# Expert stage: a small Pool-engine instruction placed ahead of each indirect gather and scatter

A Trainium2 kernel in raw Bass, reviewed for correctness before it was run.

## The reference

~~~python
import numpy as np
import jax
import jax.numpy as jnp
def _softmax(x, axis=-1):
    return jax.nn.softmax(x, axis=axis)
def _gelu(x):
    return jax.nn.gelu(x, approximate=True)
def _silu(x):
    return jax.nn.silu(x)
def _sigmoid(x):
    return jax.nn.sigmoid(x)
def _layernorm(x, axis=-1, eps=1e-05):
    m = jnp.mean(x, axis=axis, keepdims=True)
    v = jnp.var(x, axis=axis, keepdims=True)
    return (x - m) / jnp.sqrt(v + eps)
def _scatter_add(tgt, idx, src, axis=0):
    return tgt.at[idx].add(src)
def _segment_sum(src, seg, n):
    return jax.ops.segment_sum(src, seg, n)
kernel_name = 'mk_adaln_d1_jaxref_r4_151434'
def setup_inputs(seed: int=0):
    np.random.seed(seed)
    _w = jnp.asarray
    def _L0_attn_setup():
        import jax, jax.numpy as jnp
        import numpy as np
        import math
        B, S, DIM, HEADS = (2, 512, 256, 16)
        def _alibi_slopes(n_heads):
            def pow2_slopes(n):
                start = 2 ** (-2 ** (-(math.log2(n) - 3)))
                return [start * start ** i for i in range(n)]
            if math.log2(n_heads).is_integer():
                slopes = pow2_slopes(n_heads)
            else:
                closest = 2 ** math.floor(math.log2(n_heads))
                slopes = pow2_slopes(closest)
                slopes += pow2_slopes(2 * closest)[0::2][:n_heads - closest]
            return np.asarray(slopes, dtype=np.float32).reshape(n_heads, 1, 1)
        key = jax.random.key(seed)
        k1, k2, k3 = jax.random.split(key, 3)
        x = jax.random.normal(k1, (B, S, DIM), dtype=jnp.float32)
        W_qkv = jax.random.normal(k2, (3 * DIM, DIM), dtype=jnp.float32) * 0.02
        W_o = jax.random.normal(k3, (DIM, DIM), dtype=jnp.float32) * 0.02
        return {'x': x, 'W_qkv': W_qkv, 'W_o': W_o}
    _L0_attn_in = _L0_attn_setup()
    def _L0_ffn_setup():
        import jax, jax.numpy as jnp
        import numpy as np
        D_MODEL = 256
        D_HIDDEN = 1024
        N_EXPERTS = 8
        B, S = (2, 512)
        key = jax.random.key(seed)
        ks = jax.random.split(key, 4)
        sd = 1.0 / np.sqrt(D_MODEL)
        sh = 1.0 / np.sqrt(D_HIDDEN)
        return {'x': jax.random.normal(ks[0], (B, S, D_MODEL), dtype=jnp.float32), 'Wg': jax.random.normal(ks[1], (D_MODEL, N_EXPERTS), dtype=jnp.float32) * sd, 'bg': jnp.zeros((N_EXPERTS,), dtype=jnp.float32), 'W1': jax.random.normal(ks[2], (N_EXPERTS, D_MODEL, D_HIDDEN), dtype=jnp.float32) * sd, 'b1': jnp.zeros((N_EXPERTS, D_HIDDEN), dtype=jnp.float32), 'W2': jax.random.normal(ks[3], (N_EXPERTS, D_HIDDEN, D_MODEL), dtype=jnp.float32) * sh, 'b2': jnp.zeros((N_EXPERTS, D_MODEL), dtype=jnp.float32)}
    _L0_ffn_in = _L0_ffn_setup()
    _L0_c = _w((lambda *s: np.random.randn(*s).astype(np.float32) * 0.05)(2, 256))
    _L0_wmod = _w((lambda *s: np.random.randn(*s).astype(np.float32) * 0.05)(256, 6 * 256) * 256 ** (-0.5))
    _d = {'L0_attn_x': _L0_attn_in['x'], 'L0_attn_W_qkv': _L0_attn_in['W_qkv'], 'L0_attn_W_o': _L0_attn_in['W_o'], 'L0_ffn_Wg': _L0_ffn_in['Wg'], 'L0_ffn_bg': _L0_ffn_in['bg'], 'L0_ffn_W1': _L0_ffn_in['W1'], 'L0_ffn_b1': _L0_ffn_in['b1'], 'L0_ffn_W2': _L0_ffn_in['W2'], 'L0_ffn_b2': _L0_ffn_in['b2'], 'L0_c': _L0_c, 'L0_wmod': _L0_wmod}
    _x0 = _d['L0_attn_x']
    _d['L0_attn_x'] = jax.random.normal(jax.random.fold_in(jax.random.key(seed), 1), (2, 2048, 256), dtype=_x0.dtype)
    del _x0
    return _d
def reference(L0_attn_x, L0_attn_W_qkv, L0_attn_W_o, L0_ffn_Wg, L0_ffn_bg, L0_ffn_W1, L0_ffn_b1, L0_ffn_W2, L0_ffn_b2, L0_c, L0_wmod):
    def _L0_attn_ref(x, W_qkv, W_o):
        import jax, jax.numpy as jnp
        import numpy as np
        import math
        B, S, DIM, HEADS = (2, 512, 256, 16)
        def _alibi_slopes(n_heads):
            def pow2_slopes(n):
                start = 2 ** (-2 ** (-(math.log2(n) - 3)))
                return [start * start ** i for i in range(n)]
            if math.log2(n_heads).is_integer():
                slopes = pow2_slopes(n_heads)
            else:
                closest = 2 ** math.floor(math.log2(n_heads))
                slopes = pow2_slopes(closest)
                slopes += pow2_slopes(2 * closest)[0::2][:n_heads - closest]
            return np.asarray(slopes, dtype=np.float32).reshape(n_heads, 1, 1)
        b, s, d = x.shape
        h = HEADS
        hd = d // h
        scale = hd ** (-0.5)
        qkv = x @ W_qkv.T
        q, k, v = jnp.split(qkv, 3, axis=-1)
        q = q.reshape(b, s, h, hd).transpose(0, 2, 1, 3)
        k = k.reshape(b, s, h, hd).transpose(0, 2, 1, 3)
        v = v.reshape(b, s, h, hd).transpose(0, 2, 1, 3)
        scores = jnp.einsum('bhqd,bhkd->bhqk', q, k) * scale
        pos = jnp.arange(s)
        rel = (pos[None, :] - pos[:, None]).astype(scores.dtype)
        slopes = jnp.asarray(_alibi_slopes(h))
        scores = scores - slopes * rel
        causal_mask = pos[None, :] > pos[:, None]
        scores = jnp.where(causal_mask, jnp.finfo(scores.dtype).min, scores)
        weights = jax.nn.softmax(scores, axis=-1)
        out = jnp.einsum('bhqk,bhkd->bhqd', weights, v)
        out = out.transpose(0, 2, 1, 3).reshape(b, s, d)
        return out @ W_o.T
    def _L0_ffn_ref(x, Wg, bg, W1, b1, W2, b2):
        import jax, jax.numpy as jnp
        import numpy as np
        D_MODEL = 256
        D_HIDDEN = 1024
        N_EXPERTS = 8
        B, S = (2, 512)
        logits = jnp.einsum('bsd,de->bse', x, Wg) + bg
        expert_idx = jnp.argmax(logits, axis=-1)
        h = jax.nn.gelu(jnp.einsum('bsd,edh->bseh', x, W1) + b1, approximate=False)
        y = jnp.einsum('bseh,ehd->bsed', h, W2) + b2
        out = jnp.take_along_axis(y, expert_idx[:, :, None, None], axis=2)[:, :, 0, :]
        return out
    x = L0_attn_x
    mod = (_silu(L0_c) @ L0_wmod).reshape(L0_c.shape[0], 6, 1, -1)
    sa, ca, ga, sb, cb, gb = (mod[:, 0], mod[:, 1], mod[:, 2], mod[:, 3], mod[:, 4], mod[:, 5])
    ga = (2 * (ga >= 0) - 1) * jnp.maximum(jnp.abs(ga), 0.25)
    gb = (2 * (gb >= 0) - 1) * jnp.maximum(jnp.abs(gb), 0.25)
    h = _layernorm(x, axis=-1) * (1 + ca) + sa
    x = x + ga * _L0_attn_ref(h, L0_attn_W_qkv, L0_attn_W_o)
    h = _layernorm(x, axis=-1) * (1 + cb) + sb
    x = x + gb * _L0_ffn_ref(h, L0_ffn_Wg, L0_ffn_bg, L0_ffn_W1, L0_ffn_b1, L0_ffn_W2, L0_ffn_b2)
    return x
_drawn_inputs = setup_inputs
def setup_inputs(seed=0):
    import zlib
    import numpy as np
    out = dict(_drawn_inputs(seed))
    spreads = {'L0_ffn_bg': (0.0, 0.1), 'L0_ffn_b1': (0.0, 0.465), 'L0_ffn_b2': (0.0, 0.321)}
    factors = {'L0_attn_W_qkv': 3.097, 'L0_attn_W_o': 3.676}
    for name, (base, spread) in spreads.items():
        noise = np.random.default_rng([zlib.crc32(name.encode()), seed]).standard_normal(out[name].shape)
        drawn = base * np.exp(spread * noise) if base else spread * noise
        out[name] = jnp.asarray(drawn.astype(out[name].dtype))
    for name, factor in factors.items():
        out[name] = (out[name] * factor).astype(out[name].dtype)
    return out
~~~

## The kernel before

This version passed the check below.

Parts that the change does not touch are left out, as marked.

~~~python
import concourse.bass as bass
from concourse import mybir
from contextlib import ExitStack
import numpy as np
fp32 = mybir.dt.float32
bf16 = mybir.dt.bfloat16
i32 = mybir.dt.int32
ALU = mybir.AluOpType
ACT = mybir.ActivationFunctionType
AX = mybir.AxisListType
P = 128
B, S, D, H = 2, 2048, 256, 16
HD = D // H
KC = D // P
NTOK = B * S
CH = 512
TPC = CH // P
NCH = NTOK // CH
CPB = S // CH
NT = NTOK // P
G = 4
NG = H // G
HW = 32
NIT = B * NG
E, F = 8, 1024
FC = F // P
SLOTS = NT + E - 1
ROW = D + 1
EPS = 1e-5
SCALE = HD ** -0.5
LOADS = 15
Q_PART = [0, 0, 1, 0, 1, 2]
K_PART = [0, 1, 0, 2, 1, 0]
R_POS = 6 * HD
R_MAX = R_POS + 3
R_ALL = R_MAX + 3
PIECE = 1024
LAG = 0.55
SLACK = 0.02
ROWS_AFTER, NORM_AFTER = 6, 6
CUT = 4
C_ID, C_MQ, C_MK, C_TRI, C_SMALL = 0, P, 2 * P, 3 * P, 4 * P
C_RANK, C_THR, C_TOKEN = C_SMALL, C_SMALL + E, C_SMALL + E + NT
C_TILE = C_TOKEN + NT
C_END = C_TILE + SLOTS + 1
# ... lines 46 to 65 left out
PIECES = max_pieces()
NP = len(PIECES)
STEPS = [(c, kb) for c in range(CPB) for kb in range(TPC * (c + 1))]
NS = len(STEPS)
CHUNK_END = [max(k for k, p in enumerate(PIECES) if p[0] == c) for c in range(CPB)]
# ... lines 71 to 76 left out
UNITS = [sum(len(step_units(s)) for s in range(n)) for n in range(NS + 1)]
# ... lines 78 to 169 left out
def open_stage(nc, ctx):
    def sb(name, shape, dt=fp32):
        return ctx.enter_context(nc.sbuf_tensor(name, shape, dt))
    def pb(name, shape, dt=fp32):
        return ctx.enter_context(nc.psum_tensor(name, shape, dt))
    def sem(name):
        return ctx.enter_context(nc.semaphore(name))
# ... lines 177 to 188 left out
def stage_qkv(nc, g):
    with ExitStack() as ctx:
        sb, pb, sem = open_stage(nc, ctx)
        NQ, NPARTS, NREST = 4, 5, 3
# ... lines 193 to 199 left out
        NA = H * S // P
# ... lines 201 to 234 left out
        NF = 4
        NU = NCH * NF
        TABLES = NIT + 4
        with nc.Block() as block:
# ... lines 239 to 305 left out
            def _(v):
# ... lines 307 to 311 left out
                def norm(n):
# ... lines 313 to 318 left out
                    link(last)
                    nc.vector.tensor_scalar(ve[:], mv[:, :, 1], EPS, None, ALU.add).then_inc(var_done, 1)
                    v.wait_ge(sd_done, n + 1)
                    link(nc.vector.reciprocal(rs[:], sd[:]))
# ... lines 323 to 329 left out
                v.wait_ge(exp_done, 1)
                link(nc.vector.tensor_scalar(e1[:], ex[:], 1.0, None, ALU.add))
                link(nc.vector.reciprocal(rc[:], e1[:]))
                nc.vector.tensor_tensor(sc[:], rc[:], cT[:], ALU.mult).then_inc(silu_done, 1)
# ... lines 334 to 339 left out
                nc.vector.tensor_copy(shift[:], ps_col[:, 0:KC, :])
                nc.vector.tensor_scalar(gain[:], ps_col[:, KC:2 * KC, :], 1.0, None, ALU.add).then_inc(cols_read, 1)
                v.wait_ge(rows_done, 1)
                nc.vector.tensor_copy(mod[:], ps_row).then_inc(rows_read, 1)
                v.wait_ge(rows_read, 1)
                nc.vector.tensor_scalar(mod[:, 2, :], mod[:, 2, :], 1.0, None, ALU.add)
                for i, row in ((0, 0), (1, 3)):
                    nc.vector.tensor_scalar(sgn[:, i, :], mod[:, row, :], 0.0, 2.0, ALU.is_ge, ALU.mult)
# ... lines 348 to 377 left out
            def _(act):
# ... lines 379 to 412 left out
                second_part(NU - 1)
            @block.gpsimd
            def _(gp):
                def link(ins):
                    link.n += 1
                    ins.then_inc(split, 1)
                    gp.wait_ge(split, link.n)
                link.n = 0
                for i in range(2):
                    nc.gpsimd.memset(vp[:, i, :, :, HD:HW], 0.0).then_inc(vp_set, 1)
                gp.wait_ge(vp_set, 2)
                for i in range(2):
                    nc.gpsimd.memset(vp[:, i, :, :, HD:HD + 1], 1.0).then_inc(vp_set, 1)
                link(nc.gpsimd.memset(one[:], 1.0))
                for src, left, pieces, ready in ((al, alr, alp, al_in), (bb, bbr, bbp, bb_in)):
                    gp.wait_ge(ready, 16 if src is al else 32)
                    link(nc.gpsimd.tensor_copy(pieces[:, 0, :], src[:]))
                    link(nc.gpsimd.tensor_tensor(left[:], src[:], pieces[:, 0, :], ALU.subtract))
                    link(nc.gpsimd.tensor_copy(pieces[:, 1, :], left[:]))
                    link(nc.gpsimd.tensor_tensor(left[:], left[:], pieces[:, 1, :], ALU.subtract))
                    link(nc.gpsimd.tensor_copy(pieces[:, 2, :], left[:]))
                for u in range(NU):
                    gp.wait_ge(part2, u + 1)
                    nc.gpsimd.tensor_tensor(parts[:, u % NPARTS, 2, :], rest[:, u % NREST, :],
                                            parts[:, u % NPARTS, 1, :], ALU.subtract).then_inc(part3, 1)
            @block.tensor
# ... lines 439 to 488 left out
def stage_attention(nc, g):
    with ExitStack() as ctx:
# ... lines 491 to 513 left out
        MOPS = 5
# ... lines 515 to 525 left out
        with nc.Block() as block:
# ... lines 527 to 680 left out
            def _(v):
# ... lines 682 to 713 left out
                over(v, do)
            @block.gpsimd
            def _(gp):
                def do(items, n, u, first):
                    for kind, dr, *a in items:
# ... lines 719 to 721 left out
                        done = 0
                        gp.wait_ge(mx_done, q + 1)
                        if not isinstance(q, int) or q >= 1:
                            gp.wait_ge(m_turned, q)
                        for i in range(3):
                            nc.gpsimd.tensor_tensor(ms[:, :, :, i], mx[:], none[:], ALU.add).then_inc(pool, 1)
                            done += 1
                            if i < 2:
                                gp.wait_ge(pool, q * MOPS + done)
                                nc.gpsimd.tensor_tensor(mx[:], mx[:], ms[:, :, :, i], ALU.subtract
                                                        ).then_inc(pool, 1)
                                done += 1
                                gp.wait_ge(pool, q * MOPS + done)
                gp.sem_inc(pv_done, 2)
                nc.gpsimd.memset(none[:], 0.0).then_inc(none_set, 1)
                nc.gpsimd.memset(filler[:, 0:D], 0.0).then_inc(filler_set, 1)
                nc.gpsimd.memset(filler[:, D:ROW], float(NTOK)).then_inc(filler_set, 1)
                gp.wait_ge(none_set, 1)
                over(gp, do)
def stage_mix(nc, g):
    with ExitStack() as ctx:
        sb, pb, sem = open_stage(nc, ctx)
        RING = 4
        NAT, NX = 3, 3
# ... lines 746 to 769 left out
        MIX, SUM, NORM, TURN, GATE = 1, 1, 2, 5, 6
        def at_tile(u):
            return u // TPC, u % TPC
        with nc.Block() as block:
# ... lines 774 to 862 left out
                        nc.scalar.copy(aT[:, u % 2, :, :], ps_i[:, u % 2, 0:D].rearrange("p (k t) -> p k t", k=KC)
                                       ).then_inc(i_copied, 1)
                    w = u - NORM
                    if 0 <= w < NT:
                        act.wait_ge(mv_ready, w + 1)
                        if w >= RING:
                            act.wait_ge(rs_ready, w - RING + 1)
                        nc.scalar.activation(sd[:, w % RING:w % RING + 1], mv[:, w % RING, 1:2], ACT.Sqrt,
                                             bias=eps[:, 0:1]).then_inc(sd_ready, 1)
                    w = u - TURN
                    if 0 <= w < NT:
                        act.wait_ge(turned, w + 1)
                        if w >= 2:
                            act.wait_ge(l_done, w - 1)
                        nc.scalar.copy(hT[:, w % 2, :, :], ps_t[:, w % 2, 0:D].rearrange("p (k t) -> p k t", k=KC)
                                       ).then_inc(h_copied, 1)
            @block.vector
            def _(v):
                v.wait_ge(g.mix_in, 16 * 4)
                nc.vector.memset(eps[:], EPS)
                nc.vector.tensor_copy(g.h2[:, :, D], g.const[:, C_TOKEN:C_TOKEN + NT]).then_inc(g.numbered, 1)
                for b in range(B):
                    for k in range(KC):
                        last = nc.vector.tensor_tensor(wo[:, b, k, :], wo_in[:, k, :], g.mod[:, b, 0, :], ALU.mult)
                last.then_inc(wo_ready, 1)
                for u in range(NT + GATE + 2):
                    if u < NT:
                        n, t = at_tile(u)
                        if t == 0:
                            v.wait_ge(x_in[n % NX], 16 * (n // NX + 1))
                        v.wait_ge(a_done, u + 1)
                        nc.vector.tensor_tensor(x1[:, n % NX, t, :], ps_a[:, u % 2, 0:D], x1[:, n % NX, t, :], ALU.add
                                                ).then_inc(x1_ready, 1)
                    w = u - 1
                    if 0 <= w < NT:
                        v.wait_ge(st_ready, w + 1)
                        if w >= RING:
                            v.wait_ge(scaled, w - RING + 1)
                            v.wait_ge(sd_ready, w - RING + 1)
                        nc.vector.bn_aggr(mv[:, w % RING, :], st[:, w % RING, :]).then_inc(mv_ready, 1)
                    w = u - 2
                    if 0 <= w < NT:
                        v.wait_ge(sd_ready, w + 1)
                        if w >= RING:
                            v.wait_ge(h_ready, w - RING + 1)
                        nc.vector.reciprocal(rs[:, w % RING:w % RING + 1], sd[:, w % RING:w % RING + 1]
                                             ).then_inc(rs_ready, 1)
                    if u < NT:
                        v.wait_ge(x1_ready, u + 1)
                        if u >= RING:
                            v.wait_ge(mv_ready, u - RING + 1)
                        nc.vector.bn_stats(st[:, u % RING, :], x1[:, n % NX, t, :]).then_inc(st_ready, 1)
                    w = u - 1
                    if 0 <= w < NT:
                        n, t = at_tile(w)
                        v.wait_ge(mv_ready, w + 1)
                        if w >= RING:
                            v.wait_ge(h_ready, w - RING + 1)
                        nc.vector.scalar_tensor_tensor(g.h2[:, w, 0:D], x1[:, n % NX, t, :],
                                                       mv[:, w % RING, 0:1], g.mod[:, w // (NT // B), 2, :],
                                                       ALU.subtract, ALU.mult).then_inc(scaled, 1)
                    w = u - 2
                    if 0 <= w < NT:
                        v.wait_ge(rs_ready, w + 1)
                        v.wait_ge(scaled, w + 1)
                        nc.vector.scalar_tensor_tensor(g.h2[:, w, 0:D], g.h2[:, w, 0:D], rs[:, w % RING:w % RING + 1],
                                                       g.mod[:, w // (NT // B), 1, :], ALU.mult, ALU.add
                                                       ).then_inc(h_ready, 1)
                    n = (u - GATE - 1) // TPC - 1
                    if (u - GATE - 1) % TPC == 0 and n >= 0:
                        v.wait_ge(l_done, TPC * (n + 1))
                        nc.vector.tensor_tensor(g.logits[:, n * TPC:(n + 1) * TPC, :],
                                                ps_l[:, n % 2, 0:TPC * E].rearrange("p (t e) -> p t e", e=E),
                                                bg[:].unsqueeze(1).to_broadcast([P, TPC, E]), ALU.add
                                                ).then_inc(l_read, 1)
def stage_route(nc, g):
    with ExitStack() as ctx:
        sb, pb, sem = open_stage(nc, ctx)
        top = sb("top", [P, NT])
        key = sb("key", [P, NT, E])
        hot = sb("hot", [P, NT, E])
        ones = sb("ones4", [P, P])
        run = sb("run", [P, 2, NT, E])
        tot = sb("tot", [P, NT, E])
        over = sb("over", [P, E, NT])
        tiles = sb("tiles", [P, E])
        cum = sb("cum", [P, 2, E])
        base = sb("base", [P, E])
        slot = sb("slot", [P, NT, E])
        slot_f = sb("slot_f", [P, NT])
        of_tile = sb("of_tile", [P, SLOTS + 1, E])
        exp_f = sb("exp_f", [P, SLOTS + 1])
        ps_p = pb("ps_p", [P, NT, E])
        ps_n = pb("ps_n", [P, NT, E])
        dve, hot_done, sums, slots_done, scattered = (
            sem("dve4"), sem("hot_done"), sem("sums4"), sem("slots_done"), sem("scattered"))
        rank = g.const[:, C_RANK:C_RANK + E]
        with nc.Block() as block:
            @block.vector
            def _(v):
                def link(ins):
                    link.n += 1
                    ins.then_inc(dve, 1)
                    v.wait_ge(dve, link.n)
                link.n = 0
                rank_b = rank.unsqueeze(1).to_broadcast([P, NT, E])
                nc.vector.memset(ones[:], 1.0)
                link(nc.vector.tensor_reduce(top[:], g.logits[:], AX.X, ALU.max))
                link(nc.vector.tensor_tensor(hot[:], g.logits[:], top[:].unsqueeze(2).to_broadcast([P, NT, E]),
                                             ALU.is_equal))
                link(nc.vector.tensor_tensor(key[:], hot[:], rank_b, ALU.mult))
                link(nc.vector.tensor_reduce(top[:], key[:], AX.X, ALU.max))
                nc.vector.tensor_tensor(hot[:], rank_b, top[:].unsqueeze(2).to_broadcast([P, NT, E]),
                                        ALU.is_equal).then_inc(hot_done, 1)
                v.wait_ge(sums, 1)
                nc.vector.tensor_copy(run[:, 0, :, :], ps_n[:])
                link(nc.vector.tensor_copy(tot[:], ps_n[:]))
                i, d = 0, 1
                while d < NT:
                    nc.vector.tensor_copy(run[:, 1 - i, 0:d, :], run[:, i, 0:d, :])
                    link(nc.vector.tensor_tensor(run[:, 1 - i, d:NT, :], run[:, i, d:NT, :], run[:, i, 0:NT - d, :],
                                                 ALU.add))
                    i, d = 1 - i, 2 * d
                link(nc.vector.tensor_tensor(over[:], run[:, i, NT - 1, :].unsqueeze(2).to_broadcast([P, E, NT]),
                                             g.const[:, C_THR:C_THR + NT].unsqueeze(1).to_broadcast([P, E, NT]),
                                             ALU.is_gt))
                link(nc.vector.tensor_reduce(tiles[:], over[:], AX.X, ALU.add))
                link(nc.vector.tensor_copy(cum[:, 0, :], tiles[:]))
                j, d = 0, 1
                while d < E:
                    nc.vector.tensor_copy(cum[:, 1 - j, 0:d], cum[:, j, 0:d])
                    link(nc.vector.tensor_tensor(cum[:, 1 - j, d:E], cum[:, j, d:E], cum[:, j, 0:E - d], ALU.add))
                    j, d = 1 - j, 2 * d
                link(nc.vector.tensor_tensor(base[:], cum[:, j, :], tiles[:], ALU.subtract))
                link(nc.vector.tensor_scalar(base[:], base[:], float(P), None, ALU.mult))
                link(nc.vector.tensor_tensor(slot[:], run[:, i, :, :], tot[:], ALU.subtract))
                link(nc.vector.tensor_tensor(slot[:], ps_p[:], slot[:], ALU.add))
                link(nc.vector.tensor_tensor(slot[:], slot[:], base[:].unsqueeze(1).to_broadcast([P, NT, E]), ALU.add))
                link(nc.vector.tensor_tensor(slot[:], slot[:], hot[:], ALU.mult))
                link(nc.vector.tensor_reduce(slot_f[:], slot[:], AX.X, ALU.add))
                nc.vector.tensor_copy(g.slots[:], slot_f[:]).then_inc(slots_done, 1)
                link(nc.vector.tensor_tensor(of_tile[:], cum[:, j, :].unsqueeze(1).to_broadcast([P, SLOTS + 1, E]),
                                             g.const[:, C_TILE:C_END].unsqueeze(2).to_broadcast([P, SLOTS + 1, E]),
                                             ALU.is_le))
                link(nc.vector.tensor_reduce(exp_f[:], of_tile[:], AX.X, ALU.add))
                link(nc.vector.tensor_scalar(g.expert[:], exp_f[:], float(E - 1), None, ALU.min))
            @block.tensor
            def _(pe):
                pe.wait_ge(hot_done, 1)
                nc.tensor.matmul(ps_p[:].rearrange("p t e -> p (t e)"), g.const[:, C_TRI:C_TRI + P],
                                 hot[:].rearrange("p t e -> p (t e)"), start=True, stop=True)
                nc.tensor.matmul(ps_n[:].rearrange("p t e -> p (t e)"), ones[:],
                                 hot[:].rearrange("p t e -> p (t e)"), start=True, stop=True).then_inc(sums, 1)
            @block.gpsimd
            def _(gp):
                gp.wait_ge(slots_done, 1)
                gp.wait_ge(g.numbered, 1)
                for t in range(NT):
                    nc.gpsimd.indirect_dma_start(
                        out=g.sorted_h, out_offset=bass.IndirectOffsetOnAxis(ap=g.slots[:, t:t + 1], axis=0),
                        in_=g.h2[:, t, :], in_offset=None).then_inc(scattered, 16)
                gp.wait_ge(scattered, 16 * NT)
def stage_experts(nc, g):
    with ExitStack() as ctx:
        sb, pb, sem = open_stage(nc, ctx)
        b1s = sb("b1s", [3, E, F], bf16)
        b2s = sb("b2s", [3, E, D], bf16)
        one3 = sb("one3", [3, P], bf16)
        ht = sb("ht", [P, 2, ROW])
        number = sb("number", [P, 2])
        index = sb("index", [P, 2], i32)
        batch = sb("batch", [P, B])
        gate0 = sb("gate0", [P, D])
        gate = sb("gate", [P, 2, D])
        xg = sb("xg", [P, 2, D])
        hT = sb("hT5", [P, 2, KC, P])
        ge = sb("ge", [P, 2, F])
        gT = sb("gT", [P, FC, P])
        ys = sb("ys", [P, 2, D])
        ps_x = pb("ps_x", [P, CH])
        ps_1 = pb("ps_1", [P, 2, CH])
        ps_g = pb("ps_g", [P, 2, CH])
        ps_y = pb("ps_y", [P, CH])
        w_in, set5 = sem("w_in5"), sem("set5")
        h_in = [sem(f"h_in{i}") for i in range(2)]
        x_turned, x_copied, f_done, g_done, g_turned, g_copied, y_done, y_copied = (
            sem("x_turned"), sem("x_copied"), sem("f_done"), sem("g_done"), sem("g_turned"), sem("g_copied"),
            sem("y_done"), sem("y_copied"))
        y_out = [sem(f"y_out{i}") for i in range(2)]
        xg_in = [sem(f"xg_in{i}") for i in range(2)]
        steps = sem("steps5")
        numbered, prepared, y_ready, xg_set = sem("numbered5"), sem("prepared"), sem("y_ready5"), sem("xg_set")
        def tiles(eng, body):
            assert SLOTS % 2
            for i in range(3):
                body(i, i % 2, i // 2)
            with eng.Fori(0, SLOTS // 2 - 1) as n:
                body(n * 2 + 3, 1, n + 1)
                body(n * 2 + 4, 0, n + 2)
        def reached(i, least):
            return not isinstance(i, int) or i >= least
        with nc.Block() as block:
            @block.sync
            def _(sp):
                sp.dma_start(b1s[:], g.b1_rows.rearrange("s (e n) -> s e n", e=E)).then_inc(w_in, 16)
                sp.dma_start(b2s[:], g.b2_rows.rearrange("s (e n) -> s e n", e=E)).then_inc(w_in, 16)
                def body(i, u, half_i):
                    sp.wait_ge(x_copied, i + 1)
                    sp.dma_start(ht[:, u, :], g.sorted_h[bass.ds((i + 2) * P, P), :]).then_inc(h_in[u], 16)
                for i in range(2):
                    sp.dma_start(ht[:, i, :], g.sorted_h[i * P:(i + 1) * P, :]).then_inc(h_in[i], 16)
                tiles(sp, body)
                sp.wait_ge(h_in[0], 16 * (SLOTS // 2 + 2))
                sp.wait_ge(h_in[1], 16 * (SLOTS // 2 + 1))
            @block.gpsimd
            def _(gp):
                def body(i, u, half_i):
                    if reached(i, 1):
                        scatter(i - 1, 1 - u)
                    gp.wait_ge(prepared, i + 1)
                    nc.gpsimd.indirect_dma_start(
                        out=xg[:, u, :], out_offset=None, in_=g.x1_rows,
                        in_offset=bass.IndirectOffsetOnAxis(ap=index[:, u:u + 1], axis=0),
                        bounds_check=last, oob_is_err=False).then_inc(xg_in[u], 16)
                def scatter(i, u):
                    gp.wait_ge(y_ready, i + 1)
                    nc.gpsimd.indirect_dma_start(
                        out=g.out.rearrange("b s d -> (b s) d"),
                        out_offset=bass.IndirectOffsetOnAxis(ap=index[:, u:u + 1], axis=0),
                        in_=ys[:, u, :], in_offset=None,
                        bounds_check=last, oob_is_err=False).then_inc(y_out[u], 16)
                last = gp.to_reg(NTOK - 1)
                nc.gpsimd.memset(one3[:], 1.0).then_inc(set5, 1)
                nc.gpsimd.memset(xg[:], 0.0).then_inc(xg_set, 1)
                gp.wait_ge(xg_set, 1)
                tiles(gp, body)
                scatter(SLOTS - 1, 0)
                gp.wait_ge(y_out[0], 16 * (SLOTS // 2 + 1))
                gp.wait_ge(y_out[1], 16 * (SLOTS // 2))
            @block.tensor
            def _(pe):
                def turn_in(i, u, half_i):
                    pe.wait_ge(h_in[u], (half_i + 1) * 16)
                    if reached(i, 1):
                        pe.wait_ge(x_copied, i)
                    for k in range(KC):
                        mm = nc.tensor.transpose(ps_x[:, k * P:(k + 1) * P], ht[:, u, k * P:(k + 1) * P],
                                                 g.const[:, C_ID:C_ID + P])
                    mm.then_inc(x_turned, 1)
                def up(i, u, half, e):
                    pe.wait_ge(x_copied, i + 1)
                    if reached(i, 1):
                        pe.wait_ge(g_done, i * 2 + half - 1)
                    cols = slice(half * CH, (half + 1) * CH)
                    nc.tensor.matmul(ps_1[:, half, :], one3[:], b1s[:, bass.ds(e, 1), cols]
                                     .rearrange("s a n -> s (a n)"), start=True, stop=False)
                    for k in range(KC):
                        mm = nc.tensor.matmul(ps_1[:, half, :], hT[:, u, k, :],
                                              g.w1[k][:, bass.ds(e, 1), cols].rearrange("p a n -> p (a n)"),
                                              start=False, stop=(k == KC - 1))
                    mm.then_inc(f_done, 1)
                def turn_hidden(i, u):
                    for half in range(2):
                        pe.wait_ge(g_done, i * 2 + half + 1)
                        if reached(i, 1):
                            pe.wait_ge(g_copied, i * 2 + half - 1)
                        for k in range(FC // 2):
                            f = half * FC // 2 + k
                            mm = nc.tensor.transpose(ps_g[:, half, k * P:(k + 1) * P], ge[:, u, f * P:(f + 1) * P],
                                                     g.const[:, C_ID:C_ID + P])
                        mm.then_inc(g_turned, 1)
                def down(i):
                    e = pe.value_load(g.expert[0:1, bass.ds(i, 1)], min_val=0, max_val=E - 1)
                    pe.wait_ge(y_copied, i + 1)
                    nc.tensor.matmul(ps_y[:, 0:D], one3[:], b2s[:, bass.ds(e, 1), :].rearrange("s a n -> s (a n)"),
                                     start=True, stop=False)
                    for f in range(FC):
                        if f % (FC // 2) == 0:
                            pe.wait_ge(g_copied, i * 2 + f // (FC // 2) + 1)
                        mm = nc.tensor.matmul(ps_y[:, 0:D], gT[:, f, :],
                                              g.w2_s[:, f, bass.ds(e, 1), :].rearrange("p a n -> p (a n)"),
                                              start=False, stop=(f == FC - 1))
                    mm.then_inc(y_done, 1)
                def body(i, u, half_i):
                    e = pe.value_load(g.expert[0:1, bass.ds(i, 1)], min_val=0, max_val=E - 1)
                    up(i, u, 0, e)
                    up(i, u, 1, e)
                    turn_in(i + 1, 1 - u, half_i + u)
                    if reached(i, 1):
                        down(i - 1)
                    turn_hidden(i, u)
                pe.wait_ge(set5, 1)
                pe.wait_ge(w_in, 32)
                turn_in(0, 0, 0)
                pe.wait_ge(g.w1_in, 16 * KC)
                pe.wait_ge(g.w2_in, 16 * FC)
                tiles(pe, body)
                down(SLOTS - 1)
            @block.scalar
            def _(act):
                def body(i, u, half_i):
                    for half in range(2):
                        act.wait_ge(f_done, i * 2 + half + 1)
                        nc.scalar.activation(ge[:, u, half * CH:(half + 1) * CH], ps_1[:, half, :], ACT.Gelu
                                             ).then_inc(g_done, 1)
                tiles(act, body)
            @block.vector
            def _(v):
                def turned_in(i, u):
                    v.wait_ge(x_turned, i + 1)
                    nc.vector.tensor_copy(number[:, u:u + 1], ht[:, u, D:ROW]).then_inc(numbered, 1)
                    nc.vector.tensor_copy(hT[:, u, :, :], ps_x[:, 0:D].rearrange("p (k t) -> p k t", k=KC)
                                          ).then_inc(x_copied, 1)
                def prepare(i, u, half_i):
                    v.wait_ge(numbered, i + 1)
                    if reached(i, 2):
                        v.wait_ge(y_out[u], half_i * 16)
                    nc.vector.tensor_scalar(batch[:, 0:1], number[:, u:u + 1], float(S), None, ALU.is_lt)
                    nc.vector.tensor_scalar(batch[:, 1:2], number[:, u:u + 1], float(S), None, ALU.is_ge)
                    nc.vector.tensor_copy(index[:, u:u + 1], number[:, u:u + 1]).then_inc(steps, 1)
                    v.wait_ge(steps, i * 2 + 1)
                    nc.vector.tensor_scalar(gate0[:], g.mod[:, 0, 3, :], batch[:, 0:1], None, ALU.mult
                                            ).then_inc(steps, 1)
                    v.wait_ge(steps, i * 2 + 2)
                    nc.vector.scalar_tensor_tensor(gate[:, u, :], g.mod[:, 1, 3, :], batch[:, 1:2], gate0[:],
                                                   ALU.mult, ALU.add).then_inc(prepared, 1)
                def output(i, u, half_i):
                    v.wait_ge(y_done, i + 1)
                    v.wait_ge(prepared, i + 1)
                    nc.vector.tensor_tensor(ys[:, u, :], ps_y[:, 0:D], gate[:, u, :], ALU.mult).then_inc(y_copied, 1)
                    v.wait_ge(y_copied, i + 2)
                    v.wait_ge(xg_in[u], half_i * 16 + 16)
                    nc.vector.tensor_tensor(ys[:, u, :], ys[:, u, :], xg[:, u, :], ALU.add).then_inc(y_ready, 1)
                def body(i, u, half_i):
                    turned_in(i + 1, 1 - u)
                    if reached(i, 1):
                        output(i - 1, 1 - u, half_i + u - 1)
                    for half in range(2):
                        v.wait_ge(g_turned, i * 2 + half + 1)
                        nc.vector.tensor_copy(gT[:, half * FC // 2:(half + 1) * FC // 2, :],
                                              ps_g[:, half, :].rearrange("p (k t) -> p k t", t=P)
                                              ).then_inc(g_copied, 1)
                    prepare(i, u, half_i)
                v.sem_inc(y_copied, 1)
                turned_in(0, 0)
                tiles(v, body)
                output(SLOTS - 1, 0, SLOTS // 2)
def build(nc, g, stages=(1, 2, 3, 4, 5)):
    def dram(name, shape, dt):
        return nc.dram_tensor(name, shape, dt, kind="Internal").ap()
    g.qk_rows = dram("qk_rows", (NIT, 2, 3, G * HD, S), bf16)
    g.v_rows = dram("v_rows", (NIT, S, P), fp32)
    g.pos_rows = dram("pos_rows", (NIT, 3, G * S), bf16)
    g.one_rows = dram("one_rows", (3, G * S), bf16)
    g.mod_rows = dram("mod_rows", (B, 4, D), fp32)
    g.att_rows = dram("att_rows", (NIT, P, S // P, G * HD), fp32)
    g.b1_rows = dram("b1_rows", (3, E * F), bf16)
    g.b2_rows = dram("b2_rows", (3, E * D), bf16)
    g.x1_rows = dram("x1_rows", (NTOK, D), fp32)
    g.sorted_h = dram("sorted_h", ((SLOTS + 2) * P, ROW), fp32)
    with ExitStack() as ctx:
        sb, pb, sem = open_stage(nc, ctx)
        g.const = sb("const", [P, C_END])
        g.ident_b = sb("ident_b", [P, P], bf16)
        g.mask_q = sb("mask_q", [P, P], bf16)
        g.mask_k = sb("mask_k", [P, P], bf16)
        g.mod = sb("mod", [P, B, 4, D])
        g.wo_in = sb("wo_in", [P, KC, D])
        g.wg_s = sb("wg_s", [P, KC, E])
        g.bg_s = sb("bg_s", [P, E])
        g.logits = sb("logits", [P, NT, E])
        g.slots = sb("slots", [P, NT], i32)
        g.expert = sb("expert", [P, SLOTS + 1], i32)
        g.numbered = sem("numbered")
        g.mix_in, g.w1_in, g.w2_in, g.ones_in = sem("mix_in"), sem("w1_in"), sem("w2_in"), sem("ones_in")
        g.loaded = [sem(f"loaded{i}") for i in range(2)]
        g.w1 = [sb("w1_0", [P, E, F])]
        with ExitStack() as rounds:
            def buffer(name, shape, dt):
                return rounds.enter_context(nc.sbuf_tensor(name, shape, dt))
            g.kh = buffer("kh", [P, 2, G, S], bf16)
            g.qh = buffer("qh", [P, 2, G, S], bf16)
            g.vh = buffer("vh", [P, 2, S // P, P], fp32)
            if 1 in stages: stage_qkv(nc, g)
            if 2 in stages: stage_attention(nc, g)
        g.w1.append(sb("w1_1", [P, E, F]))
        g.w2_s = sb("w2_s", [P, FC, E, D])
        with ExitStack() as mid:
            g.h2 = mid.enter_context(nc.sbuf_tensor("h2", [P, NT, ROW], fp32))
            if 3 in stages: stage_mix(nc, g)
            if 4 in stages: stage_route(nc, g)
        if 5 in stages: stage_experts(nc, g)
def constants():
    c = np.zeros((P, C_END), np.float32)
    i, j = np.arange(P)[:, None], np.arange(P)[None, :]
    c[:, C_ID:C_ID + P] = i == j
    c[:, C_MQ:C_MQ + P] = np.where(j > i, -1e30, 0.0)
    c[:, C_MK:C_MK + P] = np.where(j < i, -1e30, 0.0)
    c[:, C_TRI:C_TRI + P] = i < j
    c[:, C_RANK:C_RANK + E] = E - np.arange(E)
    c[:, C_THR:C_THR + NT] = P * np.arange(NT)
    c[:, C_TOKEN:C_TOKEN + NT] = P * np.arange(NT) + i
    c[:, C_TILE:C_END] = np.arange(SLOTS + 1)
    start = 2.0 ** (-2.0 ** -(np.log2(H) - 3))
    slopes = np.array([start * start ** i for i in range(H)], np.float32)
    alibi = -slopes[:, None] * np.arange(S, dtype=np.float32)[None, :]
    return c, alibi.astype(np.float32)
def laid_out(inputs):
    a = {k: np.ascontiguousarray(np.asarray(v)) for k, v in inputs.items()}
    const, alibi = constants()
# ... lines 1273 to 1282 left out
def kernel(**inputs):
# ... lines 1284 to 1287 left out
    for name, a in laid_out(inputs).items():
        arrays["in_" + name] = a
        g.__dict__[name] = nc.dram_tensor("in_" + name, a.shape, mybir.dt.from_np(a.dtype), kind="ExternalInput").ap()
    g.out = nc.dram_tensor("out_0", (B, S, D), fp32, kind="ExternalOutput").ap()
# ... lines 1292 to 1295 left out
~~~

## The change

The expert stage issues two indirect DMAs per tile from the Pool queue: a gather of residual rows into `xg` and a scatter of finished rows to the output. This version puts a one-column Pool add, `hold()`, between the semaphore wait and each of those DMAs, so that an ordinary Pool instruction runs before the descriptors are generated. The add reads column 0 of a new two-column buffer `held` and writes column 1. The buffer is zeroed once at the start, and the start-up wait is raised to cover that memset.

~~~diff
--- before.py
+++ after.py
@@ -1034,8 +1034,9 @@
         batch = sb("batch", [P, B])
         gate0 = sb("gate0", [P, D])
         gate = sb("gate", [P, 2, D])
         xg = sb("xg", [P, 2, D])
+        held = sb("held", [P, 2])
         hT = sb("hT5", [P, 2, KC, P])
         ge = sb("ge", [P, 2, F])
         gT = sb("gT", [P, FC, P])
         ys = sb("ys", [P, 2, D])
@@ -1075,27 +1076,32 @@
                 sp.wait_ge(h_in[0], 16 * (SLOTS // 2 + 2))
                 sp.wait_ge(h_in[1], 16 * (SLOTS // 2 + 1))
             @block.gpsimd
             def _(gp):
+                def hold():
+                    nc.gpsimd.tensor_tensor(held[:, 1:2], held[:, 0:1], held[:, 0:1], ALU.add)
                 def body(i, u, half_i):
                     if reached(i, 1):
                         scatter(i - 1, 1 - u)
                     gp.wait_ge(prepared, i + 1)
+                    hold()
                     nc.gpsimd.indirect_dma_start(
                         out=xg[:, u, :], out_offset=None, in_=g.x1_rows,
                         in_offset=bass.IndirectOffsetOnAxis(ap=index[:, u:u + 1], axis=0),
                         bounds_check=last, oob_is_err=False).then_inc(xg_in[u], 16)
                 def scatter(i, u):
                     gp.wait_ge(y_ready, i + 1)
+                    hold()
                     nc.gpsimd.indirect_dma_start(
                         out=g.out.rearrange("b s d -> (b s) d"),
                         out_offset=bass.IndirectOffsetOnAxis(ap=index[:, u:u + 1], axis=0),
                         in_=ys[:, u, :], in_offset=None,
                         bounds_check=last, oob_is_err=False).then_inc(y_out[u], 16)
                 last = gp.to_reg(NTOK - 1)
                 nc.gpsimd.memset(one3[:], 1.0).then_inc(set5, 1)
                 nc.gpsimd.memset(xg[:], 0.0).then_inc(xg_set, 1)
-                gp.wait_ge(xg_set, 1)
+                nc.gpsimd.memset(held[:], 0.0).then_inc(xg_set, 1)
+                gp.wait_ge(xg_set, 2)
                 tiles(gp, body)
                 scatter(SLOTS - 1, 0)
                 gp.wait_ge(y_out[0], 16 * (SLOTS // 2 + 1))
                 gp.wait_ge(y_out[1], 16 * (SLOTS // 2))
~~~

## The check

The check is the build for the chip, then a run in the instruction-level simulator with its race detector on. The run must end, and the outputs must be finite and agree with the reference within bounds. The ways it can end:

A. it passes
B. a data race: two accesses to the same memory (SBUF, PSUM or DRAM) that nothing orders, a PSUM bank conflict among them
C. a semaphore race: a wait that different increments can meet, or an increment or clear that is not ordered with a wait and can change what the wait sees
D. deadlock or hang: instructions wait on each other for ever, whether the build finds the cycle, the simulator stops, or the run times out
E. NaN or inf turns up in an output or on the way
F. wrong values: finite, but they differ from the reference by more than the check allows
G. a read of memory that was never written or still holds another tile's data, or an access out of bounds
H. the build refuses the kernel: no space, an operand or instruction that the hardware rules do not allow, or a check of the builder such as low-precision accumulation
I. the chip stops the program with an error

## The review, before the run

**Start-up.** `memset(xg)` and `memset(held)` each add 1 to `xg_set`, and `gp.wait_ge(xg_set, 2)` can only be met by both. Every read of `held[:, 0:1]` therefore follows its write. Column 1 is also zeroed before the first add. `one3` still signals `set5` alone. No uninitialised read is found.

**Semaphore counts.** `hold()` increments nothing and no other wait changes. `prepared`, `y_ready`, `xg_in[u]` and `y_out[u]` keep the counts of the version that passed. With SLOTS = 39, the final waits remain 16·20 on `y_out[0]` and 16·19 on `y_out[1]`. The add itself waits on nothing, so no new cycle of waits appears.

**Space and operand rules.** `held` is 8 bytes per partition. Resident tensors come to about 143 KiB: `w1_0`, `w1_1` and `w2_s` take 128 KiB, and `mod`, `const`, `wo_in` and the rest fill the remainder. The stage adds about 43 KiB. That totals about 186 KiB, below the roughly 208 KiB usable per partition. Operands are fp32 in SBUF, all start at partition 0, and use an ALU op already used on Pool. The shift keeps `hT5` and later fp32 tensors element-aligned.

**Numerics.** The sum is 0 + 0 and nothing reads column 1. Output values cannot change.

**Existing buffers.** `index`, `xg` and `ys` are untouched by the add. Their chains stay in place: `prepared` before the gather, `xg_in` before the residual add, `y_ready` before the scatter, and `y_out` before `index` is rewritten.

**Column 1 of `held`.** Every call runs `nc.gpsimd.tensor_tensor(held[:, 1:2], held[:, 0:1], held[:, 0:1], ALU.add)`. There are 39 gathers and 39 scatters, so 78 writes go to the same bytes. None carries a `then_inc`, so no wait can directly observe that one of them has completed.

In `body(1)` the Pool stream is: wait `y_ready >= 1`, add, scatter 0, wait `prepared >= 2`, add, gather 1. `prepared` reaches 2 from VectorE's `prepare(1)`. That path depends on `numbered`, `steps` and `output(0)`. `reached(i, 2)` is false for i = 1, so no `y_out` wait is involved. Even in later trips, `y_out[u]` concerns scatter i-2, not scatter i-1. Nothing in the path to the second add depends on the first add or on the DMA behind it. The pair is separated only by Pool program order.

From a gather's add to the following scatter's add there is an indirect path through `xg_in` and `y_ready`. It counts only if the DMA's completion also implies completion of the Pool add before it. For the scatter-to-gather pair even that path is absent.

The Trainium skill's GPSIMD Engine Reference says that consecutive Pool instructions are not a barrier between the cores, and that completion gates only whatever waits on the instruction's semaphore. Here each core rewrites its own partitions, so the stored value on silicon is harmless. A detector that orders accesses by observed completion would still see two unordered writes.

Off TensorE, the rest of the kernel never leaves such a pair in the shown code. In `stage_qkv`, Pool waits `vp_set >= 2` between two memsets that overlap. `stage_mix` makes VectorE wait on its own `scaled`, `h_ready` and `mv_ready` before rewriting a ring slot. `prepare` and `output` wait on `steps`, `prepared` and `y_copied` for same-engine reuse. That discipline suggests same-engine hazards are checked, writes after writes included. It is not proof: a detector that accepts in-order writes of one engine would pass this version.

The least trusted place is the repeated unsignalled write of `held[:, 1:2]`, first clearly exposed between scatter 0 and gather 1.

Chances: A 0.35, B 0.58, C 0.01, D 0.02, E 0.005, F 0.005, G 0.01, H 0.015, I 0.005.

Forecast: B

## The result

The version failed with a data race.

~~~text
RaceCondition: Single-core race (core 0)
WRITE(held) without proper synchronization with prior op WRITE(held) which is Pool instruction #251, but this WRITE is only synchronized with Pool instructions through #250.
Prior Instruction I-11592 :  PL TensorTensor wait:S[prepared]>=1 out=[dt.float32@held_set+1:[[2, 128], [1, 1]]] in=[dt.float32@held_set:[[2, 128], [1, 1]], dt.float32@held_set:[[2, 128], [1, 1]]] op=AluOpType.add 
Current Instruction I-11595 :  PL TensorTensor wait:S[y_ready5]>=1 out=[dt.float32@held_set+1:[[2, 128], [1, 1]]] in=[dt.float32@held_set:[[2, 128], [1, 1]], dt.float32@held_set:[[2, 128], [1, 1]]] op=AluOpType.add 
~~~

## The repair

A later version passed the same check. Against the failing version:

~~~diff
--- before.py
+++ after.py
@@ -1045,19 +1045,19 @@
         ps_g = pb("ps_g", [P, 2, CH])
         ps_y = pb("ps_y", [P, CH])
         w_in, set5 = sem("w_in5"), sem("set5")
         h_in = [sem(f"h_in{i}") for i in range(2)]
         x_turned, x_copied, f_done, g_done, g_turned, g_copied, y_done, y_copied = (
             sem("x_turned"), sem("x_copied"), sem("f_done"), sem("g_done"), sem("g_turned"), sem("g_copied"),
             sem("y_done"), sem("y_copied"))
         y_out = [sem(f"y_out{i}") for i in range(2)]
         xg_in = [sem(f"xg_in{i}") for i in range(2)]
-        steps = sem("steps5")
+        steps, holds = sem("steps5"), sem("holds")
         numbered, prepared, y_ready, xg_set = sem("numbered5"), sem("prepared"), sem("y_ready5"), sem("xg_set")
         def tiles(eng, body):
             assert SLOTS % 2
             for i in range(3):
                 body(i, i % 2, i // 2)
             with eng.Fori(0, SLOTS // 2 - 1) as n:
                 body(n * 2 + 3, 1, n + 1)
                 body(n * 2 + 4, 0, n + 2)
         def reached(i, least):
@@ -1071,32 +1071,34 @@
                     sp.wait_ge(x_copied, i + 1)
                     sp.dma_start(ht[:, u, :], g.sorted_h[bass.ds((i + 2) * P, P), :]).then_inc(h_in[u], 16)
                 for i in range(2):
                     sp.dma_start(ht[:, i, :], g.sorted_h[i * P:(i + 1) * P, :]).then_inc(h_in[i], 16)
                 tiles(sp, body)
                 sp.wait_ge(h_in[0], 16 * (SLOTS // 2 + 2))
                 sp.wait_ge(h_in[1], 16 * (SLOTS // 2 + 1))
             @block.gpsimd
             def _(gp):
-                def hold():
-                    nc.gpsimd.tensor_tensor(held[:, 1:2], held[:, 0:1], held[:, 0:1], ALU.add)
+                def hold(earlier):
+                    if reached(earlier, 1):
+                        gp.wait_ge(holds, earlier)
+                    nc.gpsimd.tensor_tensor(held[:, 1:2], held[:, 0:1], held[:, 0:1], ALU.add).then_inc(holds, 1)
                 def body(i, u, half_i):
                     if reached(i, 1):
                         scatter(i - 1, 1 - u)
                     gp.wait_ge(prepared, i + 1)
-                    hold()
+                    hold(i * 2)
                     nc.gpsimd.indirect_dma_start(
                         out=xg[:, u, :], out_offset=None, in_=g.x1_rows,
                         in_offset=bass.IndirectOffsetOnAxis(ap=index[:, u:u + 1], axis=0),
                         bounds_check=last, oob_is_err=False).then_inc(xg_in[u], 16)
                 def scatter(i, u):
                     gp.wait_ge(y_ready, i + 1)
-                    hold()
+                    hold(i * 2 + 1)
                     nc.gpsimd.indirect_dma_start(
                         out=g.out.rearrange("b s d -> (b s) d"),
                         out_offset=bass.IndirectOffsetOnAxis(ap=index[:, u:u + 1], axis=0),
                         in_=ys[:, u, :], in_offset=None,
                         bounds_check=last, oob_is_err=False).then_inc(y_out[u], 16)
                 last = gp.to_reg(NTOK - 1)
                 nc.gpsimd.memset(one3[:], 1.0).then_inc(set5, 1)
                 nc.gpsimd.memset(xg[:], 0.0).then_inc(xg_set, 1)
                 nc.gpsimd.memset(held[:], 0.0).then_inc(xg_set, 1)
~~~

## Which parts matter

Each of these was run through the same check:

- only the part of the repair at lines 1054 to 1054 (from `steps = sem("steps5")`) of the failing version: failed with a data race, as before

## Why

The cause is the body of `hold()`: `nc.gpsimd.tensor_tensor(held[:, 1:2], held[:, 0:1], held[:, 0:1], ALU.add)`. Every call writes the same column of `held`. The instruction carries no `then_inc`, and after the start-up memsets only the DMAs on the Pool queue of this stage carry one, so no wait directly observes that an add has finished.

The waits in the message identify the two calls. The prior add carries `S[prepared]>=1`. That is `gp.wait_ge(prepared, i + 1)` in `body` with i = 0, ahead of gather 0. The current add carries `S[y_ready5]>=1`. That is `gp.wait_ge(y_ready, i + 1)` in `scatter(0, 0)`, which `body(1, ...)` calls first. The two are successive calls of `hold()`.

A chain of events does lie between them. Gather 0 is issued after the first add and increments `xg_in[0]`. VectorE waits for that in `output(0, ...)` and then increments `y_ready`, which Pool waits on. The increment on `xg_in[0]` belongs to the DMA, however, and the detector does not take the DMA's completion as proof that the Pool add before it has completed.

The newest Pool work the second add is known to follow is "through #250", while the prior add is #251. This fits the start-up wait `gp.wait_ge(xg_set, 2)`, which covers the memsets and nothing later. That #250 is the `held` memset is likely but was not counted out.

The reads are not at fault. Column 0 is written once, before the `xg_set` wait, and the adds write only column 1. The conflict is write after write.

The repair gives each add `.then_inc(holds, 1)` and makes each later add wait with `gp.wait_ge(holds, earlier)`. The call sites supply the count. Gather i passes `i * 2` and scatter i passes `i * 2 + 1`, and the stream alternates gather 0, scatter 0, gather 1, and so on. Each argument is therefore the number of adds already issued.

The first call passes 0 and `reached(earlier, 1)` skips its wait. In the `Fori` loop the argument is not an `int`, so the wait is always present. With SLOTS = 39 the last call waits for 77 and makes the 78th increment. Only these adds raise `holds`, so a wait for n means that n adds have completed. This is a true ordering of the writes, not a way round the checker.

No line of the repair is unrelated. The declaration `steps, holds = sem("steps5"), sem("holds")` only supplies the semaphore, and the run with that line alone failed with a data race, as before. The increment, the wait and the counts were not run separately.

The message names one race, and no run shows whether the pair scatter 0 to gather 1 would also be reported. The code orders that pair by even less, since no completion path from the first add or its DMA leads to the second.

## On a chip

Harm to the output is not to be expected: all of these adds store 0 + 0 into a column that nothing reads, so the order of the writes cannot show. The Trainium skill's GPSIMD Engine Reference warns that consecutive Pool instructions are no barrier between the Q7 cores, but the stale reads it describes concern partitions written by a different core, and here each core works on its own. This rests on that page and the code; no chip run is shown.

## The review in hindsight

The forecast was right, and for the right reason. The deciding step was to take the one buffer that the change adds, count the 78 writes to `held[:, 1:2]`, and observe that "None carries a `then_inc`, so no wait can directly observe that one of them has completed." Comparing this with the rest of the kernel, where `vp_set`, `steps` and `y_copied` order same-engine reuse, raised the weight on a detector that checks such pairs.

One detail was off. The review called the pair "first clearly exposed between scatter 0 and gather 1". The tool stopped one call earlier, at the pair of gather 0 and scatter 0. The review did consider that pair, and said the path through `xg_in` and `y_ready` counts only if the DMA's completion also implies completion of the Pool add. The run shows that the detector does not count it so. The gather's `.then_inc(xg_in[u], 16)` sits on the DMA and not on the add, so the earlier pair could have been named first.

## What to carry to other kernels

When a change adds an instruction only for its timing or side effect, treat its destination like any other buffer: off TensorE, for a second write to the same bytes, find the completion increment that shows the first has finished and the wait on it before the second, or an explicit drain between them, on the same engine too. The increment need not sit on the first write itself: in `prepare`, the two unsignalled writes of `batch` are followed by a VectorE copy that raises `steps`, and that version passed. A later DMA's semaphore did not stand in, in this checker, for the completion of the compute instruction issued before it. A repeated helper with no `then_inc` and a fixed output is worth finding first, and where its calls share a semaphore of their own, as `holds` here, the count each call waits for should equal the number of earlier calls, through every loop trip.
